# A change to a kernel

A Trainium2 kernel in Tile for eight cores. Each change is traced through the code before it is run; then its result is given, and at the end why.

## The inputs

From the reference program:

~~~python
kernel_name = 'mk_rec_standalone_d1_rec_r8_e3acd2'
_drawn_inputs = setup_float32
def setup_float32(seed: int=0):
    np.random.seed(seed)
    _w = jnp.asarray
    def _rec_inputs():
        import jax
        import jax.numpy as jnp
        _rk = jax.random.key(0)
        r_x0 = -0.000292821 + 1.00034 * jax.random.normal(jax.random.fold_in(_rk, 1), (512, 32, 64), jnp.float32)
        return r_x0
    r_x0 = _rec_inputs()
    def _L0_rec_setup():
        import jax, jax.numpy as jnp
        import numpy as np
        BATCH, FIELD, EMB = (256, 32, 64)
        LAYER_SIZES = [64, 64, 64]
        OUT_DIM = 1
        FINAL_DIM = sum(LAYER_SIZES)
        def _cin_layer(W, b, xk, x0):
            return jnp.einsum('ohm,bhd,bmd->bod', W, xk, x0) + b[None, :, None]
        key = jax.random.key(0)
        ks = jax.random.split(key, 10)
        inp = {'x0': jax.random.normal(ks[0], (BATCH, FIELD, EMB), dtype=jnp.float32), 'W1': jax.random.normal(ks[1], (LAYER_SIZES[0], FIELD, FIELD), dtype=jnp.float32) * 0.05, 'b1': jax.random.normal(ks[2], (LAYER_SIZES[0],), dtype=jnp.float32) * 0.05, 'W2': jax.random.normal(ks[3], (LAYER_SIZES[1], LAYER_SIZES[0], FIELD), dtype=jnp.float32) * 0.05, 'b2': jax.random.normal(ks[4], (LAYER_SIZES[1],), dtype=jnp.float32) * 0.05, 'W3': jax.random.normal(ks[5], (LAYER_SIZES[2], LAYER_SIZES[1], FIELD), dtype=jnp.float32) * 0.05, 'b3': jax.random.normal(ks[6], (LAYER_SIZES[2],), dtype=jnp.float32) * 0.05, 'W_out': jax.random.normal(ks[7], (FINAL_DIM, OUT_DIM), dtype=jnp.float32) * 0.05, 'b_out': jax.random.normal(ks[8], (OUT_DIM,), dtype=jnp.float32) * 0.05}
        return inp
    _L0_rec_all = _L0_rec_setup()
    _L0_rec_in = {k: v for k, v in _L0_rec_all.items() if k in ('W1', 'b1', 'W2', 'b2', 'W3', 'b3', 'W_out', 'b_out')}
    del _L0_rec_all
    return {'r_x0': r_x0, 'L0_rec_W1': _L0_rec_in['W1'], 'L0_rec_b1': _L0_rec_in['b1'], 'L0_rec_W2': _L0_rec_in['W2'], 'L0_rec_b2': _L0_rec_in['b2'], 'L0_rec_W3': _L0_rec_in['W3'], 'L0_rec_b3': _L0_rec_in['b3'], 'L0_rec_W_out': _L0_rec_in['W_out'], 'L0_rec_b_out': _L0_rec_in['b_out']}
def setup_float32(seed=0):
    import zlib
    import numpy as np
    out = dict(_drawn_inputs(seed))
    spreads = {}
    factors = {'L0_rec_b2': 6.441}
    for name, (base, spread) in spreads.items():
        noise = np.random.default_rng([zlib.crc32(name.encode()), seed]).standard_normal(out[name].shape)
        drawn = base * np.exp(spread * noise) if base else spread * noise
        out[name] = jnp.asarray(drawn.astype(out[name].dtype))
    for name, factor in factors.items():
        out[name] = (out[name] * factor).astype(out[name].dtype)
    return out
def setup_inputs():
    return {k: jnp.asarray(v).astype(jnp.bfloat16) for k, v in setup_float32(0).items()}
~~~

## The kernel

This version passes the check below.

~~~python
from concourse import bass, mybir
BF = mybir.dt.bfloat16
F32 = mybir.dt.float32
ALU = mybir.AluOpType
ACTF = mybir.ActivationFunctionType
def input_shard_spec():
    return {"r_x0": (("core_a", "core_b", "hbm"), None, None)}
def kernel(tc, ins, outs):
    nc = tc.nc
    x = ins["r_x0"]
    W1, W2, W3 = ins["L0_rec_W1"], ins["L0_rec_W2"], ins["L0_rec_W3"]
    b1, b2, b3 = ins["L0_rec_b1"], ins["L0_rec_b2"], ins["L0_rec_b3"]
    wo, bo = ins["L0_rec_W_out"], ins["L0_rec_b_out"]
    out = outs[0]
    PE, DVE, ACT, POOL = nc.tensor, nc.vector, nc.scalar, nc.gpsimd
    with (
        tc.sbuf_pool(name="sb", bufs=1) as sb,
        tc.psum_pool(name="pm", bufs=4) as pm,
        tc.tile_pool(name="dr", bufs=1, space=bass.MemoryType.DRAM) as dr,
    ):
        pe_cm = tc.psum_pool(name="pe", bufs=2)
        pe = pe_cm.__enter__()
        X = sb.tile([128, 1024], BF, name="X")
        xv = x[:, :, :].rearrange("(b q) h d -> (q h) b d", q=4)
        Xd = [dr.tile([128, 512], BF, name=f"Xd{c}") for c in range(2)]
        W3s = sb.tile([64, 2048], BF, name="W3s")
        W1s = sb.tile([64, 1024], BF, name="W1s")
        W2x = sb.tile([64, 4096], BF, name="W2x")
        wcol = sb.tile([64, 3], BF, name="wcol")
        bcol = sb.tile([64, 1], BF, name="bcol")
        b2d = sb.tile([128, 1], BF, name="b2d")
        bw = sb.tile([128, 2], BF, name="bw")
        bwf = sb.tile([128, 2], F32, name="bwf")
        boc = sb.tile([64, 1], BF, name="boc")
        XB = sb.tile([128, 4, 1024], BF, name="XB")
        XA = [sb.tile([128, 4, 1024], BF, name=f"XA{t}") for t in range(2)]
        F = [sb.tile([128, 4, 1024], BF, name=f"F{t}") for t in range(4)]
        XX = sb.tile([128, 1024], BF, name="XX")
        cols = [slice(512 * c, 512 * c + 512) for c in range(2)]
        def view(t, rows, off, dims):
            a = t[rows]
            return bass.AP(a.tensor, a.offset + off, [a.ap[0]] + dims)
        I32 = sb.tile([128, 32], BF, name="I32")
        I24 = sb.tile([128, 2, 24], BF, name="I24")
        I2 = sb.tile([128, 64], BF, name="I2")
        I2h = sb.tile([128, 64], BF, name="I2h")
        I4 = mybir.dt.int32
        D1 = sb.tile([128, 64], I4, name="D1")
        E1 = sb.tile([128, 32], I4, name="E1")
        E2 = sb.tile([128, 64], I4, name="E2")
        B2 = [sb.tile([128, 2], BF, name=f"B2{c}") for c in range(2)]
        BD = sb.tile([128, 2], F32, name="BD")
        mask4 = sb.tile([128, 4], BF, name="mask4")
        c64 = sb.tile([64, 32], F32, name="c64")
        L = sb.tile([128, 256], BF, name="L")
        def load_x(c, eng):
            eng.dma_start(
                out=X[:, cols[c]].rearrange("p (b d) -> p b d", d=64), in_=xv[:, 8 * c : 8 * c + 8, :],
            )
        def load_xb(q, c, eng):
            eng.dma_start(
                out=XB[:, q, cols[c]],
                in_=Xd[c][32 * q + 16 : 32 * q + 32, :].unsqueeze(0).to_broadcast([8, 16, 512]),
            )
        def load_xa(t, q, c, eng):
            eng.dma_start(
                out=XA[t][:, q, cols[c]],
                in_=X[32 * q + 8 * t : 32 * q + 8 * t + 8, cols[c]].unsqueeze(1).to_broadcast([8, 16, 512]),
            )
        SP, AQ = nc.sync, nc.scalar
        order = tc.manual_schedule()
        order.__enter__()
        I32v = I32[:].rearrange("p (f i) -> p f i", f=2)
        ALL = slice(0, 128)
        o64 = slice(0, 64)
        w1v = W1s[:].rearrange("o (i j) -> o i j", j=32)
        w1t = W1s[:].rearrange("o (i j) -> o j i", j=32)
        mine = sb.tile([2, 32], BF, name="mine")
        every = sb.tile([2, 8, 32], BF, name="every")
        warm = sb.tile([128, 512], BF, name="warm")
        LT = sb.tile([128, 2, 128], BF, name="LT")
        AH = sb.tile([128, 4, 64], BF, name="AH")
        ARD = sb.tile([128, 6, 64], BF, name="ARD")
        DU, AR = ARD[:, 0:2, :], ARD[:, 2:6, :]
        GH = sb.tile([128, 512], BF, name="GH")
        GDH = sb.tile([128, 128], BF, name="GDH")
        SH = sb.tile([64, 2, 16, 24], BF, name="SH")
        DH = sb.tile([128, 64], BF, name="DH")
        V3m = sb.tile([128, 64], BF, name="V3m")
        V3c = sb.tile([128, 128], BF, name="V3c")
        V3s = sb.tile([64, 50], BF, name="V3s")
        V3v = V3s[:].rearrange("o (h k) -> o h k", h=2)
        SW = sb.tile([128, 24, 25], BF, name="SW")
        SWf = SW[:].rearrange("p i j -> p (i j)")
        GO = sb.tile([128, 256], BF, name="GO")
        GOv = GO[:].rearrange("p (a b) -> p a b", a=16)
        GR = sb.tile([128, 2, 4, 16], BF, name="GR")
        GDU = sb.tile([128, 2, 4, 2, 16], BF, name="GDU")
        gduv = GDU[:].rearrange("p z r f c -> p z (r f c)")
        C4 = sb.tile([128, 4], BF, name="C4")
        CB = sb.tile([64, 2], F32, name="CB")
        t1 = sb.tile([64, 1], F32, name="t1")
        t2 = sb.tile([64, 1], F32, name="t2")
        t3 = sb.tile([64, 1], F32, name="t3")
        Hs = [sb.tile([128, 2, 512], BF, name=f"Hs{c}") for c in range(2)]
        P = [sb.tile([128, 2, 512], BF, name=f"P{c}") for c in range(2)]
        load_x(0, SP)
        SP.dma_start(out=W1s[:], in_=W1[:, :, :].rearrange("o a b -> o (a b)"))
        SP.dma_start(out=W3s[:], in_=W3[:, :, :].rearrange("o a b -> o (a b)"))
        SP.dma_start(out=W2x[:, 0:2048], in_=W2[:, :, :].rearrange("o a b -> o (a b)"))
        SP.dma_start(out=Xd[0][:], in_=X[:, cols[0]])
        load_x(1, SP)
        def ramp(t, step):
            POOL.iota(
                t[:], pattern=[[step, 64]], base=128, channel_multiplier=1, allow_small_or_imprecise_dtypes=True
            )
        ramp(D1, -1)
        POOL.memset(warm[:], 0.0)
        POOL.dma_start(out=wcol[:], in_=wo[:, :].rearrange("(t o) u -> o (t u)", o=64))
        POOL.dma_start(out=b2d[0:64], in_=b2[:].unsqueeze(1))
        POOL.dma_start(out=bw[:, 0:1], in_=b1[:].unsqueeze(1).unsqueeze(0).to_broadcast([2, 64, 1]))
        cc_cm = tc.collective(replica_groups=[list(range(8))], shared_outs=[every[:]], sems=1)
        cc = cc_cm.__enter__()
        (recv,) = cc.sems
        w_ps = pm.tile([128, 512], F32, name="w_ps", tag="m")
        def fill(n, w=512):
            for _ in range(n):
                PE.matmul(w_ps[:, 0:w], lhsT=warm[:, 0:128], rhs=warm[:, 0:w], start=True, stop=True)
        fill(4)
        fill(1, 128)
        DVE.tensor_scalar(out=E1[:], in0=D1[:, 0:32], scalar1=31, scalar2=None, op0=ALU.bitwise_and)
        DVE.tensor_scalar(out=I32[:], in0=E1[:], scalar1=0.0, scalar2=None, op0=ALU.is_equal)
        DVE.tensor_copy(I24[:, :, 0:16], I32v)
        DVE.tensor_copy(I24[:, :, 16:24], I32v[:, :, 0:8])
        for t in range(2):
            DVE.tensor_tensor(
                out=L[:, 128 * t : 128 * t + 128].rearrange("p (f s i) -> p f s i", f=2, s=4),
                in0=I32v.unsqueeze(2).to_broadcast([128, 2, 4, 16]),
                in1=view(I24, ALL, 4 * t + 1, [[24, 2], [1, 4], [1, 16]]), op=ALU.add,
            )
        DVE.memset(view(L, ALL, 184, [[64, 2], [1, 8]]), 0.0)
        DVE.tensor_scalar(out=E2[:], in0=D1[:], scalar1=63, scalar2=None, op0=ALU.bitwise_and)
        DVE.tensor_scalar(out=I2[:], in0=E2[:], scalar1=0.0, scalar2=None, op0=ALU.is_equal)
        DVE.tensor_scalar(out=I2h[:], in0=I2[:], scalar1=0.5, scalar2=None, op0=ALU.mult)
        for t in (GH, GDH, V3c, b2d):
            DVE.memset(t[64:128], 0.0)
        def squares(c, t, es=None, js=(0, 1)):
            if es is None:
                es = [pe.tile([128, 2, 512], F32, name="e", tag="e") for _ in range(2)]
            for q in range(2 * js[0], 2 * js[-1] + 2):
                PE.matmul(
                    es[q // 2][:, q % 2, :], lhsT=L[32 * q : 32 * q + 32, 128 * (t - 2) : 128 * (t - 2) + 128],
                    rhs=X[32 * q : 32 * q + 32, cols[c]], start=True, stop=True,
                )
            return es
        def square(c, t, j, es, split=False):
            if split:
                for i in range(2):
                    ACT.activation(F[t][:, 2 * j + i, cols[c]], es[j][:, i, :], ACTF.Square)
            else:
                ACT.activation(F[t][:, 2 * j : 2 * j + 2, cols[c]], es[j][:], ACTF.Square)
        def product(c, t, q, eng=DVE):
            eng.tensor_tensor(
                out=F[t][:, q, cols[c]], in0=XA[t][:, q, cols[c]], in1=XB[:, q, cols[c]], op=ALU.mult
            )
        def xx(c, eng):
            eng.tensor_tensor(out=XX[:, cols[c]], in0=X[:, cols[c]], in1=X[:, cols[c]], op=ALU.mult)
        accs = {}
        def half(q, c):
            h = (q + c) % 2
            return slice(64 * h, 64 * h + 64)
        def open_acc(key):
            if key not in accs:
                accs[key] = [pm.tile([128, 512], F32, name="acc", tag="m") for _ in range(2)]
        def form_tile(key, c, A, t, first=False, last=False, qs=range(4)):
            open_acc(key)
            for q in qs:
                PE.matmul(
                    accs[key][q // 2][half(q, c), :],
                    lhsT=A[:, t, :], rhs=F[t][:, q, cols[c]], start=first, stop=last,
                )
        def form_half(u, t, last):
            cs = slice(512 + 256 * u, 768 + 256 * u)
            for q in (2, 3):
                PE.matmul(
                    accs["r", 1][1 + u][half(q, 1), 0:256], lhsT=AR[:, t, :], rhs=F[t][:, q, cs],
                    start=False, stop=last,
                )
        def form_small(key, c, wt, src, first=False, last=False, qs=range(4)):
            for q in qs:
                PE.matmul(
                    accs[key][q // 2][half(q, c), :],
                    lhsT=wt[32 * q : 32 * q + 32, :], rhs=src[32 * q : 32 * q + 32, cols[c]],
                    start=first, stop=last,
                )
        def small_half(u, wt, src, first=False):
            cs = slice(512 + 256 * u, 768 + 256 * u)
            for q in (2, 3):
                PE.matmul(
                    accs["r", 1][1 + u][half(q, 1), 0:256],
                    lhsT=wt[32 * q : 32 * q + 32, :], rhs=src[32 * q : 32 * q + 32, cs], start=first, stop=False,
                )
        def h_out(c):
            for j in range(2):
                ACT.activation(Hs[c][:, j, :], accs["h", c][j][:], ACTF.Identity, bias=bwf[:, 0:1])
        def r_out(c, j, u=None):
            cs = slice(0, 512) if u is None else slice(256 * u, 256 * u + 256)
            acc = accs["r", c][j][:] if u is None else accs["r", c][j + u][:, 0:256]
            DVE.scalar_tensor_tensor(
                out=P[c][:, j, cs], in0=acc, scalar=bwf[:, 1:2], in1=Hs[c][:, j, cs], op0=ALU.add, op1=ALU.mult,
            )
        POOL.memset(mask4[:], 0.0)
        for q in range(4):
            POOL.memset(mask4[32 * q : 32 * q + 32, q : q + 1], 1.0)
        POOL.memset(GDU[:], 0.0)
        for q in range(4):
            load_xa(0, q, 0, POOL)
        for q in range(2, 4):
            load_xb(q, 0, POOL)
        for q in range(4):
            load_xa(1, q, 0, POOL)
        for q in range(3):
            load_xa(0, q, 1, POOL)
        load_xa(1, 0, 1, POOL)
        for q in range(2):
            load_xb(q, 0, SP)
        SP.dma_start(out=Xd[1][:], in_=X[:, cols[1]])
        SP.dma_start(out=bw[:, 1:2], in_=wo[0:64, :].unsqueeze(0).to_broadcast([2, 64, 1]))
        SP.dma_start(out=bcol[:], in_=b3[:].unsqueeze(1))
        SP.dma_start(out=boc[:], in_=bo[:].unsqueeze(1).to_broadcast([64, 1]))
        for q in range(4):
            load_xb(q, 1, SP)
        load_xa(0, 3, 1, SP)
        for q in range(1, 4):
            load_xa(1, q, 1, SP)
        xx(1, POOL)
        for t, h in ((B2[0], 0), (B2[1], 1), (BD, 0)):
            POOL.memset(t[:], 0.0)
            POOL.memset(t[0:64, h : h + 1], 1.0)
            POOL.memset(t[64:128, 1 - h : 2 - h], 1.0)
        POOL.memset(c64[:], 64.0)
        DVE.tensor_tensor(
            out=GH[0:64, 0:256].rearrange("o (a b) -> o a b", a=16),
            in0=w1v[:, 0:16, 16:32], in1=w1t[:, 0:16, 16:32], op=ALU.add,
        )
        for j0, n in ((0, 16), (16, 8)):
            DVE.tensor_tensor(
                out=SH[:, :, :, j0 : j0 + n],
                in0=view(W1s, o64, 0, [[16 * 33, 2], [32, 16], [1, n]]),
                in1=view(W1s, o64, 0, [[16 * 33, 2], [1, 16], [32, n]]), op=ALU.add,
            )
        DVE.tensor_copy(
            GDH[0:64].rearrange("o (r i) -> o r i", r=4),
            W1s[:, 0:1024:33].unsqueeze(1).to_broadcast([64, 4, 32]),
        )
        DVE.tensor_copy(
            GH[0:64, 256:512].rearrange("o (t f s i) -> o f t s i", t=2, f=2, s=4)[:, 0],
            view(SH, o64, 384 * 0 + 1, [[4, 2], [1, 4], [25, 16]]),
        )
        DVE.tensor_copy(
            GH[0:64, 256:512].rearrange("o (t f s i) -> o f t s i", t=2, f=2, s=4)[:, 1],
            view(SH, o64, 384 * 1 + 1, [[4, 2], [1, 4], [25, 16]]),
        )
        DVE.tensor_copy(V3v[:, :, 24:25], wcol[:, 1:2].unsqueeze(1).to_broadcast([64, 2, 1]))
        es = squares(0, 2)
        square(0, 2, 0, es)
        square(0, 2, 1, es)
        lt_ps = pm.tile([128, 2, 128], F32, name="lt_ps", tag="m")
        for t in range(2):
            PE.matmul(
                lt_ps[:, t, :], lhsT=L[:, 128 * t : 128 * t + 128],
                rhs=I32[:].unsqueeze(1).to_broadcast([128, 4, 32]), start=True, stop=True,
            )
        fill(1, 416)
        v3_ps = pm.tile([128, 16], F32, name="v3_ps", tag="m")
        for h4 in range(16):
            PE.matmul(
                v3_ps[:, h4 : h4 + 1], lhsT=W3s[:, 128 * h4 : 128 * h4 + 128], rhs=wcol[:, 2:3],
                start=True, stop=True,
            )
        fill(1)
        ah_ps = pm.tile([128, 4, 64], F32, name="ah_ps", tag="m")
        for t in range(4):
            PE.matmul(
                ah_ps[:, t, :], lhsT=GH[:, 128 * t : 128 * t + 128],
                rhs=(I2 if t < 2 else I2h)[:], start=True, stop=True,
            )
        DVE.tensor_tensor(
            out=V3m[:].rearrange("p (c q) -> p c q", q=4),
            in0=v3_ps[:].unsqueeze(2).to_broadcast([128, 16, 4]),
            in1=mask4[:].unsqueeze(1).to_broadcast([128, 16, 4]), op=ALU.mult,
        )
        ACT.mul(LT[:], lt_ps[:], -0.25)
        for m in (0, 8):
            DVE.tensor_copy(
                W2x[:, 2048:4096].rearrange("o (h m) -> o h m", m=32)[:, :, m : m + 8],
                W2x[:, 0:2048].rearrange("o (h m) -> o h m", m=32)[:, :, m + 16 : m + 24],
            )
        v3t_ps = pm.tile([64, 48], F32, name="v3t_ps", tag="m")
        PE.matmul(v3t_ps[:], lhsT=V3m[:], rhs=I24[:].rearrange("p f i -> p (f i)"), start=True, stop=True)
        es = squares(0, 3)
        square(0, 3, 0, es)
        square(0, 3, 1, es)
        DVE.tensor_copy(V3v[:, :, 0:24], v3t_ps[:].rearrange("o (h k) -> o h k", h=2))
        DVE.tensor_copy(AH[:], ah_ps[:])
        xx(0, DVE)
        DVE.tensor_copy(
            V3c[0:64].rearrange("o (r h k) -> o r h k", r=4, h=2),
            V3v[:, :, 0:16].unsqueeze(1).to_broadcast([64, 4, 2, 16]),
        )
        def fold_mm(j):
            bank = pm.tile([128, 512], F32, name=f"q_ps{j}", tag="m")
            q_ps = bank[:, 0:400].rearrange("p (m k) -> p m k", m=8)
            for i in range(8):
                m = 8 * j + i
                PE.matmul(q_ps[:, i, :], lhsT=W2x[:, m : m + 127 * 32 + 1 : 32], rhs=V3s[:], start=True, stop=True)
            return bank, q_ps
        def fold_sw(j, q_ps, f):
            DVE.tensor_copy(
                SW[64 * f : 64 * f + 64, 8 * j : 8 * j + 8, :], q_ps[64 * f : 64 * f + 64, :, 25 * f : 25 * f + 25]
            )
        def fold_go(j, q_ps):
            ms = slice(8 * j, 8 * j + 8)
            ACT.copy(GOv[0:64, ms, :], q_ps[0:64, :, 25:41])
            ACT.copy(GOv[64:128, :, ms].rearrange("p a b -> p b a"), q_ps[64:128, :, 0:16])
        _, q0 = fold_mm(0)
        q1_bank, q1 = fold_mm(1)
        dh_ps = q1_bank[:, 448:512]
        c_ps = q1_bank[:, 400:401]
        PE.matmul(c_ps, lhsT=V3c[:], rhs=b2d[:], start=True, stop=True, skip_group_check=True)
        PE.matmul(dh_ps, lhsT=GDH[:], rhs=I2[:], start=True, stop=False, skip_group_check=True)
        for t in range(2):
            PE.matmul(
                dh_ps, lhsT=LT[:, t, :], rhs=AH[:, 2 + t, :], start=False, stop=(t == 1), skip_group_check=True
            )
        for f in range(2):
            fold_sw(0, q0, f)
        fold_sw(1, q1, 0)
        fold_sw(1, q1, 1)
        DVE.tensor_copy(SW[:, 16:24, :], SW[:, 0:8, :])
        def gdu(z, f):
            ps = slice(64 * f, 64 * f + 64)
            diag = SWf[ps, 24:400:25] if z else SWf[ps, 0:416:26]
            DVE.tensor_copy(GDU[ps, z, :, f, :], diag.unsqueeze(1).to_broadcast([64, 4, 16]))
        fold_go(0, q0)
        ACT.copy(DH[:], dh_ps)
        fold_go(1, q1)
        gdu(0, 0)
        DVE.tensor_tensor(
            out=GR[:], in0=view(SW, ALL, 1, [[4, 2], [1, 4], [26, 16]]),
            in1=view(SW, ALL, 25, [[100, 2], [25, 4], [26, 16]]), op=ALU.add,
        )
        form_tile(("h", 0), 0, AH, 2, first=True)
        form_tile(("h", 0), 0, AH, 3, qs=(0, 1))
        es = squares(1, 2)
        square(1, 2, 0, es)
        form_small(("h", 0), 0, DH[:], XX)
        sm = pm.tile([128, 512], F32, name="sm", tag="m")
        sm2 = pm.tile([128, 512], F32, name="sm2", tag="m")
        for t in range(2):
            for f in range(2):
                ps = slice(64 * f, 64 * f + 64)
                PE.matmul(
                    sm[ps, 64 * t : 64 * t + 64], lhsT=GR[ps, t, :, :].rearrange("p s i -> p (s i)"),
                    rhs=I2h[ps, :], start=True, stop=True,
                )
        form_tile(("h", 0), 0, AH, 3, qs=(2, 3))
        gdu(0, 1)
        gdu(1, 0)
        gdu(1, 1)
        DVE.tensor_scalar(out=C4[:], in0=mask4[:], scalar1=c_ps, scalar2=None, op0=ALU.mult)
        DVE.tensor_copy(AR[:, 2:4, :].rearrange("p t o -> p (t o)"), sm[:, 0:128])
        product(0, 0, 0)
        square(1, 2, 1, es)
        for t in range(2):
            PE.matmul(
                sm2[:, 128 + 64 * t : 192 + 64 * t], lhsT=GO[:, 128 * t : 128 * t + 128], rhs=I2[:], start=True, stop=True
            )
        PE.matmul(sm2[:, 64:128], lhsT=gduv[:, 1, :], rhs=I2[:], start=True, stop=True)
        PE.matmul(sm2[:, 0:64], lhsT=gduv[:, 0, :], rhs=I2[:], start=True, stop=False)
        for t in range(2):
            PE.matmul(sm2[:, 0:64], lhsT=LT[:, t, :], rhs=AR[:, 2 + t, :], start=False, stop=(t == 1))
        DVE.tensor_copy(ARD[:, 0:4, :].rearrange("p t o -> p (t o)"), sm2[:, 0:256])
        for q in range(1, 4):
            product(0, 0, q)
        j0, j1 = (0, 1), (2, 3)
        form_tile(("r", 0), 0, AR, 2, first=True, qs=j0)
        form_tile(("r", 0), 0, AR, 3, qs=j0)
        form_tile(("r", 0), 0, AR, 2, first=True, qs=j1)
        form_tile(("r", 0), 0, AR, 3, qs=j1)
        es = squares(1, 3)
        square(1, 3, 0, es)
        square(1, 3, 1, es)
        pe_cm.__exit__(None, None, None)
        pr_cm = tc.psum_pool(name="pr", bufs=3)
        pr = pr_cm.__enter__()
        accs["r", 1] = [pr.tile([128, 512], F32, name="acc2", tag="r") for _ in range(3)]
        for q in range(4):
            product(0, 1, q)
        form_tile(("h", 0), 0, AH, 0)
        form_tile(("r", 0), 0, AR, 0)
        form_tile(("h", 0), 0, AH, 1, last=True)
        DVE.tensor_copy(bwf[:], bw[:])
        h_out(0)
        form_tile(("r", 0), 0, AR, 1)
        POOL.tensor_tensor(out=t1[:], in0=wcol[:, 1:2], in1=b2d[0:64], op=ALU.mult)
        POOL.tensor_tensor(out=t2[:], in0=wcol[:, 2:3], in1=bcol[:], op=ALU.mult)
        POOL.tensor_tensor(out=t3[:], in0=t1[:], in1=t2[:], op=ALU.add)
        for q in range(4):
            product(1, 0, q)
        for q in range(4):
            product(1, 1, q)
        form_tile(("r", 1), 1, AR, 2, first=True, qs=j0)
        form_tile(("r", 1), 1, AR, 3, qs=j0)
        form_small(("r", 0), 0, DU[:, 0, :], XX)
        form_small(("r", 1), 1, DU[:, 0, :], XX, qs=j0)
        small_half(0, DU[:, 0, :], XX, first=True)
        small_half(1, DU[:, 0, :], XX, first=True)
        form_small(("r", 0), 0, DU[:, 1, :], X, last=True)
        form_small(("r", 1), 1, DU[:, 1, :], X, qs=j0)
        small_half(0, DU[:, 1, :], X)
        small_half(1, DU[:, 1, :], X)
        open_acc(("h", 1))
        form_small(("h", 1), 1, DH[:], XX, first=True)
        form_tile(("h", 1), 1, AH, 2)
        form_tile(("h", 1), 1, AH, 3)
        DVE.scalar_tensor_tensor(
            out=CB[:], in0=boc[:].to_broadcast([64, 2]), scalar=1.0 / 4096.0,
            in1=t3[:].to_broadcast([64, 2]), op0=ALU.mult, op1=ALU.add,
        )
        r_out(0, 0)
        r_out(0, 1)
        for t in range(2):
            form_tile(("h", 1), 1, AH, t, last=(t == 1), qs=j0)
        ACT.activation(Hs[1][:, 0, :], accs["h", 1][0][:], ACTF.Identity, bias=bwf[:, 0:1])
        for t in range(2):
            form_tile(("r", 1), 1, AR, t, last=(t == 1), qs=j0)
        for t in range(2):
            form_tile(("h", 1), 1, AH, t, last=(t == 1), qs=j1)
        for u in range(2):
            cs = slice(256 * u, 256 * u + 256)
            ACT.activation(Hs[1][:, 1, cs], accs["h", 1][1][:, cs], ACTF.Identity, bias=bwf[:, 0:1])
        for u in range(2):
            for t in (2, 3, 0, 1):
                form_half(u, t, last=(t == 1))
        z = pm.tile([128, 8, 4], F32, name="z", tag="m")
        for cj in range(8):
            PE.matmul(
                z[:, cj, :], lhsT=X[:, 128 * cj : 128 * cj + 128], rhs=C4[:],
                start=(cj == 0), stop=False, skip_group_check=True,
            )
        def sums(c, j, ks=range(4)):
            for k in ks:
                PE.matmul(
                    z[:, 4 * c + k, 2 * j : 2 * j + 2], lhsT=P[c][:, j, 128 * k : 128 * k + 128], rhs=B2[c][:],
                    start=False, stop=True, skip_group_check=True,
                )
        sums(0, 0)
        sums(0, 1)
        r_out(1, 0)
        r_out(1, 1, 0)
        r_out(1, 1, 1)
        sums(1, 0)
        sums(1, 1, (0, 1))
        sums(1, 1, (2, 3))
        Zs = sb.tile([128, 32], F32, name="Zs")
        DVE.tensor_copy(Zs[:], z[:].rearrange("p a b -> p (a b)"))
        y_ps = pm.tile([2, 32], F32, name="y_ps", tag="m")
        PE.matmul(y_ps[:], lhsT=CB[:], rhs=c64[:], start=True, stop=False)
        PE.matmul(y_ps[:], lhsT=BD[:], rhs=Zs[:], start=False, stop=True)
        DVE.tensor_copy(mine[:], y_ps[:])
        cc.remote_dma_broadcast_einops(every[:], mine[:], remote_sem=recv, repeat="R p f -> S p R f")
        cc.wait_inc(recv, 16, acquire=[every[:]])
        cc_cm.__exit__(None, None, None)
        nc.sync.dma_start(
            out=out[:, :].rearrange("(r l q) u -> l r (q u)", l=2, q=4),
            in_=every[:].rearrange("l r (k q) -> l (r k) q", q=4),
        )
        order.__exit__(None, None, None)
        pr_cm.__exit__(None, None, None)
~~~

## The check

Each version is built for the chip and then run in the instruction-level simulator with its race detector on. The run must end, and the outputs must be finite and agree with the reference within bounds. A version can fail by a data race, a semaphore race, a deadlock, NaN or inf, wrong values, a read of memory that it has not written, or a refusal by the build. The simulator fills memory that was never written with NaN and refuses most reads of bytes that still belong to an earlier tile. Tile gives a tile its slot at its first write; tiles of one tag take their slots in the order in which the code first writes them, while other ready work may be reordered; a deadlock over slots is found when the kernel is built.

## Change 1, to the kernel above

~~~diff
--- before.py
+++ after.py
@@ -116,9 +116,9 @@
             )
         ramp(D1, -1)
         POOL.memset(warm[:], 0.0)
-        POOL.dma_start(out=wcol[:], in_=wo[:, :].rearrange("(t o) u -> o (t u)", o=64))
-        POOL.dma_start(out=b2d[0:64], in_=b2[:].unsqueeze(1))
-        POOL.dma_start(out=bw[:, 0:1], in_=b1[:].unsqueeze(1).unsqueeze(0).to_broadcast([2, 64, 1]))
+        AQ.dma_start(out=wcol[:], in_=wo[:, :].rearrange("(t o) u -> o (t u)", o=64))
+        AQ.dma_start(out=b2d[0:64], in_=b2[:].unsqueeze(1))
+        AQ.dma_start(out=bw[:, 0:1], in_=b1[:].unsqueeze(1).unsqueeze(0).to_broadcast([2, 64, 1]))
         cc_cm = tc.collective(replica_groups=[list(range(8))], shared_outs=[every[:]], sems=1)
         cc = cc_cm.__enter__()
         (recv,) = cc.sems
@@ -358,11 +358,11 @@
         sm = pm.tile([128, 512], F32, name="sm", tag="m")
         sm2 = pm.tile([128, 512], F32, name="sm2", tag="m")
         for t in range(2):
-            for f in range(2):
-                ps = slice(64 * f, 64 * f + 64)
-                PE.matmul(
-                    sm[ps, 64 * t : 64 * t + 64], lhsT=GR[ps, t, :, :].rearrange("p s i -> p (s i)"),
-                    rhs=I2h[ps, :], start=True, stop=True,
+            for k in range(4):
+                ps, fs = slice(32 * k, 32 * k + 32), slice(64 * (k // 2), 64 * (k // 2) + 64)
+                PE.matmul(
+                    sm[fs, 64 * t : 64 * t + 64], lhsT=GR[ps, t, :, :].rearrange("p s i -> p (s i)"),
+                    rhs=I2h[ps, :], start=(k % 2 == 0), stop=(k % 2 == 1),
                 )
         form_tile(("h", 0), 0, AH, 3, qs=(2, 3))
         gdu(0, 1)
~~~

### Trace

1. The diff, in order.
 - Hunk 1: the loads of `wcol`, `b2d[0:64]` and `bw[:, 0:1]` move from `POOL.dma_start` to `AQ.dma_start`. Shapes and destinations are unchanged.
 - Hunk 2: in the `sm` block the loop `for f in range(2)` with K=64 becomes `for k in range(4)` with K=32. Operand rows are `ps = 32k..32k+31`, output partitions are `fs = 64*(k//2)..+63`, and the flags become `start=(k % 2 == 0), stop=(k % 2 == 1)`. It touches `sm` (one bank, tag "m"), `GR` and `I2h`.

2. Hunk 1, name and legality. `SP, AQ = nc.sync, nc.scalar` stands above these lines, so the name exists. All three transfers go from DRAM to SBUF, bf16 to bf16, with no cast, accumulate or indirection. The Trainium skill's DMA page ties casts and accumulation to GpSimd and gives plain copies to SP or ACT. The `bw` source repeats through a zero step, as the SP load of `bw[:, 1:2]` also does; a source may repeat. The largest of the three, `wcol`, has 64 × 3 = 192 two-byte runs, far from 65,535 descriptors on an engine. No refusal follows here.

3. Hunk 1, order. Does any reader rely on the POOL queue for these bytes? Readers are `v3_ps` (`rhs=wcol[:, 2:3]`), the copy into `V3v[:, :, 24:25]`, `c_ps` (`rhs=b2d[:]`), `DVE.tensor_copy(bwf[:], bw[:])`, and the POOL products into `t1` and `t2`. Those are tile accesses, and Tile derives their semaphores from the access history rather than from the queue. POOL's read of `wcol` and `b2d` for `t1` therefore gets its wait on the ACT-issued DMA. The other writer of `b2d` is `DVE.memset(t[64:128], 0.0)`, on different partitions; `bw[:, 1:2]` is a different column. The ACT stream meets the three DMA issues before its first `square`, and they wait on nothing, so no cycle can form. Closed by the tracked tiles.

4. Hunk 2, the arithmetic. `I2h` holds 0.5 where p % 64 == o. The old f=0 sum runs over rows 0–63; the new k=0 covers rows 0–31 and k=1 rows 32–63, both into `sm[0:64]`. k=2 and k=3 cover 64–95 and 96–127 into `sm[64:128]`. The union of rows is the same, so taken one after another the sum is right. `lhsT` is [32, 64], since s × i = 4 × 16, and `rhs` is [32, 64]. Row starts 0/32/64/96 and output starts 0/64 match those `form_small` uses.

5. Hunk 2, flags, taken one after another. t=0: k=0 starts (clears the bits of quadrants 0 and 1 of the bank, writes columns 0–63), k=1 adds and stops; k=2 starts in quadrants 2 and 3, k=3 adds and stops. t=1: k=0 clears quadrants 0 and 1 again, but the t=0 group there is already closed, and clearing bits leaves data alone; columns 64–127 are then written and added. The flag sequence is sound and every element of `sm[:, 0:128]` is written before the copy into `AR[:, 2:4, :]`.

6. Hunk 2, the tiles of the array. What orders k=0 against k=1? A [32, 64] operand at row 0 occupies row group 0; at row 32 it occupies row group 1. The instructions sit next to each other on PE:
 - t=0, k=0: row tile 0, bank of `sm`, quadrants 0–1, columns 0–63.
 - t=0, k=1: row tile 32, the same bank, quadrants and columns.
 - t=0, k=2: row tile 64, quadrants 2–3.
 - t=0, k=3: row tile 96, quadrants 2–3, the same columns as k=2.
 - t=1 repeats the four at columns 64–127.
The TensorE page says matmuls with different row groups run concurrently, with starts about 4 ns apart. Here N=64, so each streams for roughly 27 ns warm and more when cold: k=1 is writing while k=0 still writes.

7. Does queue order close it? The PSUM page says different row tiles cannot access one PSUM bank at the same time, that nothing in the instruction set prevents it and software must synchronise; two TensorE writes from different row tiles into one bank × quadrant were measured to raise `PSUM_COLLISION` at 4 or more fp32 columns, and 64 columns are written here. Tile gives these two TensorE instructions queue order only, and that is not enough across row tiles of one tiling mode that write the same bank and quadrant. No instruction sits between k=0 and k=1 on PE and no other engine touches `sm` there, so there is no semaphore either. The accumulating pair is therefore unordered.

8. Comparison with the neighbours, to check that this is new. `squares` uses row tiles 32q, but each q writes its own bank, `es[q // 2][:, q % 2, :]`. `form_small` uses row tiles 32q with `half(q, c)`: for c=0, q=0 writes partitions 0–63 and q=1 writes 64–127 of one bank, and q=2, 3 go to the second tile. Different row tiles never share a quadrant there, and a quadrant's later K=32 addition comes from the same q. `small_half` also splits q=2 and q=3 by half. The removed lines had row tile 0 (K=64) in quadrants 0–1 and row tile 64 in quadrants 2–3, again disjoint. Different quadrants of one bank are the case measured clean between engines. Only the new block puts two row tiles of one tiling mode into the same quadrants.

9. Edges of the block. Before it, `form_small(("h", 0), 0, DH[:], XX)` writes the banks of `accs["h", 0]`, not `sm`. After it, `form_tile` uses all 128 rows and another bank. The DVE read of `sm` waits for the matmuls through the tracked tile. No slot, tag or size changes.

10. Weighing. Hunk 1 closes by tracked dependencies. Hunk 2 keeps sums, shapes and flags right, but k=0/k=1 and k=2/k=3, for both t, are adjacent writes from different row tiles to the same bank, quadrants and elements with nothing ordering them. This depends on no schedule choice, since PE meets the four in that sequence. The forecast is a PSUM bank conflict reported at the `sm` matmuls, as a race. The residual doubt is that the simulator might take the two in queue order, in which case the values would agree.

Verdict before the run: it fails with a data race (chance of passing: 12 in 100).

### Result

The version failed with a data race.

~~~text
concourse.bass_interp.WorkerRaceCondition: Worker process crashed during simulation: 1 (exit code 1), 2 (exit code 1), 3 (exit code 1), 4 (exit code 1), 5 (exit code 1), 6 (exit code 1), 7 (exit code 1), 8 (exit code 1)
Worker 1 raised bass_rust.PsumBankConflict: PSUM bank conflict (core 0): PE WRITE(sm_358) and the earlier PE WRITE(sm_358) both use PSUM bank 2, partitions 0-31, and nothing orders them: the earlier instruction is PE instruction #146 and engine PE is only synchronized with PE instructions through #116. PSUM collision: two Tensor Engine matmuls from different row tiles (stationary operands at SBUF partitions 0 and 32, tiling mode 32x64) write the same PSUM bank quadrant (partitions 0-63 and 0-63) without ordering. The PE array runs different row tiles of one tiling mode concurrently; on trn2 th [cut]
Prior Instruction I-360 :  PE Matmult out=[dt.float32@sm_358_set:[[512, 64], [1, 64]]] in=[dt.bfloat16@I2h_128_set:[[64, 32], [1, 64]], dt.bfloat16@GR_155_set:[[128, 32], [1, 64]]] start_tensor_calc=True stop_tensor_calc=False tile_size=(32, 64) tile_position=(0, 0) ldweights=False  layer=timed_kernel
Current Instruction I-361 :  PE Matmult out=[dt.float32@sm_358_set:[[512, 64], [1, 64]]] in=[dt.bfloat16@I2h_128_set+2048:[[64, 32], [1, 64]], dt.bfloat16@GR_155_set+4096:[[128, 32], [1, 64]]] start_tensor_calc=False stop_tensor_calc=True tile_size=(32, 64) tile_position=(32, 0) ldweights=False  layer=timed_kernel
Prior Instruction Traceback:
File "kernel.py", line 363, in kernel
PE.matmul(
Current Instruction Traceback:
File "kernel.py", line 363, in kernel
PE.matmul(
(The other workers' errors are in thi
~~~

## Trying a fix

Steps 6 and 7 found it: `I-360` and `I-361` are t=0, k=0 and k=1, row tiles 0 and 32, tile size (32, 64), both writing `sm_358` partitions 0-63. Odd k get another bank, `sm2`; C4, the last reader of `q1_bank`, is moved ahead of them.

~~~diff
--- before.py
+++ after.py
@@ -358,10 +358,13 @@
         sm = pm.tile([128, 512], F32, name="sm", tag="m")
         sm2 = pm.tile([128, 512], F32, name="sm2", tag="m")
+        smf = sb.tile([128, 128], F32, name="smf")
+        DVE.tensor_scalar(out=C4[:], in0=mask4[:], scalar1=c_ps, scalar2=None, op0=ALU.mult)
         for t in range(2):
             for k in range(4):
                 ps, fs = slice(32 * k, 32 * k + 32), slice(64 * (k // 2), 64 * (k // 2) + 64)
-                PE.matmul(
-                    sm[fs, 64 * t : 64 * t + 64], lhsT=GR[ps, t, :, :].rearrange("p s i -> p (s i)"),
-                    rhs=I2h[ps, :], start=(k % 2 == 0), stop=(k % 2 == 1),
+                part, c0 = ((sm, 64 * t), (sm2, 256 + 64 * t))[k % 2]
+                PE.matmul(
+                    part[fs, c0 : c0 + 64], lhsT=GR[ps, t, :, :].rearrange("p s i -> p (s i)"),
+                    rhs=I2h[ps, :], start=True, stop=True,
                 )
         form_tile(("h", 0), 0, AH, 3, qs=(2, 3))
@@ -369,6 +372,8 @@
         gdu(1, 0)
         gdu(1, 1)
-        DVE.tensor_scalar(out=C4[:], in0=mask4[:], scalar1=c_ps, scalar2=None, op0=ALU.mult)
-        DVE.tensor_copy(AR[:, 2:4, :].rearrange("p t o -> p (t o)"), sm[:, 0:128])
+        DVE.tensor_copy(smf[:], sm[:, 0:128])
+        DVE.tensor_tensor(
+            out=AR[:, 2:4, :].rearrange("p t o -> p (t o)"), in0=sm2[:, 256:384], in1=smf[:], op=ALU.add,
+        )
         product(0, 0, 0)
         square(1, 2, 1, es)
~~~

Each bank quadrant now gets one row tile: 0 and 64 in `sm`, 32 and 96 in `sm2`. DVE adds the partials in fp32, with one PSUM input. `sm2` columns 256-383 lie clear of 0-255. The earlier first write of `sm2` needs `q1_bank` free, and the moved `C4` supplies that. `smf` adds 512 bytes per partition. The remaining risk is a slot or group check around the earlier `sm2` write. Chance of passing: 88 in 100.

The patched version passed the check.

The run confirms that separate banks satisfy the check and that the patched order builds; the patched version was not run on a chip. It cures the fault and keeps the four K=32 pieces and the loads on `AQ`. It gives up adding each pair in PSUM: `smf` and one DVE add take that over. The odd pieces could instead follow `C4` at its old line. No run tested the move of `C4` alone.

## Why change 1 failed

The rule comes from the Trainium skill's PSUM page and the message together: different row tiles of one tiling mode run concurrently, may not write one bank × quadrant at once, and software must order them. Before the change each partition half of `sm` was summed inside one K=64 matmul, so no quadrant was shared between row tiles. A chip would be harmed too: such writes raise `PSUM_COLLISION` (status 1004) at 4 or more fp32 columns.

The trace in hindsight. Steps 6 and 7 decided it. Step 8's comparison holds per bank: in `squares` four row tiles write all four quadrants, each in a different 2 KiB bank.

Step 10's doubt, that the simulator might accept queue order, is settled: it refuses. The pairs k=2/k=3 and those of t=1 are not in the printed part of the message; they likely conflict by the same rule, and the patch parts them too. Hunk 1 stands unchanged in the patched version, so its acquittal holds in the simulator.

To carry over. When matmuls of one tiling mode take their operands from different row tiles, as when a contraction is split into pieces at different 32-row starts, check whether two of them write the same PSUM bank and quadrant with nothing but queue order between them. They need neither share columns nor accumulate into one output to conflict; correct start and stop flags and PE queue order do not order them.
